# A change to a kernel

A Trainium2 kernel in Tile. Each change is traced through the code before it is run; then its result is given, and at the end why.

## The inputs

From the reference program:

~~~python
kernel_name = 'mk_sandwich_d2_jaxref_r8_1cc07a'
~~~

The reference program's inputs, by name, type and shape:

~~~text
L0_attn_hidden_states: float32 [4, 512, 512]
L0_attn_Wq: float32 [512, 512]
L0_attn_Wkv: float32 [512, 32]
L0_attn_Wo: float32 [512, 512]
L0_ffn_q_scales: float32 [512, 16]
L0_ffn_q_vals: int32 [512, 16, 32]
L0_ffn_bias: float32 [512]
L1_attn_Wq: float32 [4096, 512]
L1_attn_Wkr: float32 [512, 512]
L1_attn_Wdk: float32 [512, 512]
L1_attn_Wupk: float32 [512, 512]
L1_attn_Wupv: float32 [1024, 512]
L1_attn_Wo: float32 [512, 4096]
L1_ffn_w_gate: float32 [8, 170, 64]
L1_ffn_w_up: float32 [8, 170, 64]
L1_ffn_w_down: float32 [8, 64, 170]
~~~

## The kernel

This version passes the check below. Parts that the changes do not touch are left out, as marked.

~~~python
from contextlib import ExitStack, nullcontext
import numpy as np
import concourse.bass as bass
import concourse.tile as tile
from concourse import mybir
from concourse.masks import make_identity
F32 = mybir.dt.float32
F32R = mybir.dt.float32r
F16 = mybir.dt.float16
BF = mybir.dt.bfloat16
I32 = mybir.dt.int32
AF = mybir.ActivationFunctionType
ALU = mybir.AluOpType
AX = mybir.AxisListType
PSUM = bass.MemoryType.PSUM
DRAM = bass.MemoryType.DRAM
B, S, D = 4, 512, 512
NT = B * S // 128
KC = D // 128
# ... lines 20 to 32 left out
def f(ap):
    return ap.bitcast(F32)
class Ctx:
    pass
# ... lines 37 to 43 left out
    c.aps = aps
# ... lines 45 to 58 left out
    c.last_pow = nc.gpsimd.tensor_tensor(rs, ve, c.mhalf, ALU.pow)
# ... lines 60 to 65 left out
        for _ in range(n if self.fine else coarse):
            yield
hop = Hop()
def ln_gen(nc, c, pool, src, name="ln_nm"):
# ... lines 70 to 76 left out
    c.last_pow = nc.gpsimd.tensor_tensor(rs, ve, c.mhalf, ALU.pow)
# ... lines 78 to 82 left out
class Tok:
    def __init__(self, n):
        self.n = n
    def take(self):
        while self.n == 0:
            yield
        self.n -= 1
    def give(self):
        self.n += 1
class Bank:
    def __init__(self, pool, tag, tok):
        self.pool, self.tag, self.tok = pool, tag, tok
    def take(self, shape):
        yield from self.tok.take()
        return self.pool.tile(shape, F32, name=self.tag, tag=self.tag)
    def give(self):
        self.tok.give()
def transpose_gen(nc, c, bank, src, dst_h, dst_l):
    ps = yield from bank.take([128, KC, 128])
    for k in range(KC):
        nc.tensor.transpose(ps[:, k, :], src[:, bass.ts(k, 128)], c.ident)
    yield from hop(1)
    nc.scalar.copy(dst_h, ps)
    yield from hop(2)
    nc.vector.tensor_tensor(dst_l, ps, f(dst_h), ALU.subtract)
    bank.give()
    yield from hop(1, 1)
def mm3_gen(nc, ps, lh, ll, rh, rl, ks, hops=2, stop=True):
    n = len(ks)
    for j, k in enumerate(ks):
        nc.tensor.matmul(ps, lh(k), rh(k), start=(j == 0), stop=False)
        nc.tensor.matmul(ps, lh(k), rl(k), start=False, stop=False)
        nc.tensor.matmul(ps, ll(k), rh(k), start=False, stop=(stop and j == n - 1))
# ... lines 116 to 118 left out
def transpose_split(nc, c, ps_pool, src, dst_h, dst_l):
    ps = ps_pool.tile([128, KC, 128], F32, name="mm", tag="mm")
    for k in range(KC):
        nc.tensor.transpose(ps[:, k, :], src[:, bass.ts(k, 128)], c.ident)
    nc.scalar.copy(dst_h, ps)
    nc.vector.tensor_tensor(dst_l, ps, f(dst_h), ALU.subtract)
def mm3(nc, ps, lh, ll, rh, rl, ks):
    n = len(ks)
    for j, k in enumerate(ks):
        nc.tensor.matmul(ps, lh(k), rh(k), start=(j == 0), stop=False)
        nc.tensor.matmul(ps, lh(k), rl(k), start=False, stop=False)
        nc.tensor.matmul(ps, ll(k), rh(k), start=False, stop=(j == n - 1))
class Gens:
    def __init__(self):
        self.q = []
    def add(self, *gs):
        self.q += gs
    def step(self, n=1):
        for _ in range(n):
            if not self.q:
                return
            g = self.q.pop(0)
            try:
                next(g)
                self.q.append(g)
            except StopIteration:
                pass
    def drain(self):
        while self.q:
# ... lines 148 to 150 left out
class A1:
    def __init__(self, tc, nc, c, aps, o_d, xtp, wqp, P):
        self.tc, self.nc, self.c, self.aps, self.o_d = tc, nc, c, aps, o_d
        self.xtp, self.wqp = xtp, wqp
        self.qsp = [P(name="a1qs" + n, bufs=1, side="right") for n in "ab"]
# ... lines 156 to 160 left out
        self.kp = P(name="a1k", bufs=1)
        self.wp = P(name="a1w", bufs=1)
        self.tmp = P(name="a1tmp", bufs=2)
        self.qp = P(name="a1q", bufs=2)
        self.sm = P(name="a1sm", bufs=6)
        self.dp = P(name="a1d", bufs=16, space=DRAM)
        self.mmp = c.mmp
        self.psS = P(name="a1psS", bufs=3, space=PSUM)
        self.psT = P(name="a1psT", bufs=2, space=PSUM)
        self.psO = P(name="a1psO", bufs=1, space=PSUM)
        self.vx, self.ot = {}, {}
        self.projected = self.exped = self.maxed = self.fronted = self.turn = self.ended = 0
        self.queries = set()
        self.q_d = {}
    def load_x0(self):
        xs = self.op.tile([128, 4, D], F32, name="ot", tag="ot")
        for t in range(4):
            self.nc.sync.dma_start(xs[:, t], self.aps["x"][bass.ts(t, 128), :])
        return {t: xs[:, t] for t in range(4)}
    def raw_x(self, i):
        return self.tmp.tile([128, 512], F32, name="x", tag="x", bufs=2)
    def load_x(self, b, t):
        x = self.tmp.tile([128, D], F32, name="x", tag="x", bufs=2)
        self.nc.sync.dma_start(x, self.aps["x"][bass.ts(b * 4 + t, 128), :])
# ... lines 185 to 191 stand in the diff
        raw = self.pp.tile([128, KC, 128], F32, name="pe", tag="pe1")
        nc.scalar.dma_start(raw, r3(aps["a0_wk"]))
        self.raw = self.pp.tile([128, KC, 512], F32, name="pe", tag="pe0")
        for k in range(KC):
            nc.sync.dma_start(self.raw[:, k], r3(aps["a0_wq"])[:, k])
        nc.sync.dma_start(self.c.mask, aps["c_mask"])
        split(nc, self.wk_h, self.wk_l, raw, nc.vector)
    def setup_wq(self):
        for k in range(KC):
            last = split(self.nc, self.wq_h[:, k], self.wq_l[:, k], self.raw[:, k], self.nc.gpsimd)
        return last
    def setup_consts(self):
        nc, aps, wp = self.nc, self.aps, self.wp
# ... lines 205 to 211 stand in the diff
            self.KS.append(k)
            return last
        last = ks(0)
        with self.tc.issue_after(last.ins):
            for m in range(4):
                q = self.qsp[m // 2].tile([128, 4, 512], F32R, name=f"QS{m}")
                nc.gpsimd.dma_start(q[48:64], aps["c_qs"][0, m])
                nc.gpsimd.dma_start(q[112:128], aps["c_qs"][1, m])
# ... lines 220 to 226 stand in the diff
        if x is None:
            x = {}
            for t in range(2):
                x[t] = self.load_x(b, t)
            yield from hop(8)
        while self.projected < 4 * b:
            yield
        xt_h = self.xtp.tile([128, KC, S], F32R, name="xt_h", tag="xt_h")
        xt_l = self.xtp.tile([128, KC, S], F32R, name="xt_l", tag="xt_l")
        self.xt = xt_h, xt_l
        for t in range(4):
            rs, nm = yield from ln_gen(nc, c, self.sm, x[t])
            xn = self.tmp.tile([128, D], F32, name="xn", tag="xn", bufs=3)
            if 1 and b > 0:
                nc.scalar.activation(xn, x[t], AF.Identity, bias=nm, scale=rs)
            else:
                ln_apply(nc, xn, x[t], rs, nm)
            if t + 2 not in x and t < 2:
                x[t + 2] = self.load_x(b, t + 2)
            yield from hop(2)
# ... lines 247 to 253 stand in the diff
            yield from tok.take()
            ps = mmp.tile([128, S], F32, name="mm", tag="mm")
        yield from mm3_gen(nc, ps, lambda k: self.wk_h[:, k], lambda k: self.wk_l[:, k],
                           lambda k: xt_h[:, k], lambda k: xt_l[:, k], range(KC))
        vt = self.qp.tile([32, S], F32, name="vt", tag="ql")
        nc.scalar.copy(vt, ps[32:64])
        yield
        for two in range(2):
            o = 64 * two
            ks = self.KS[b][:, two]
            nc.scalar.activation(ks[o:o + 48], ps[o:o + 48], AF.Copy, scale=0.25)
            yield from hop(3)
            nc.vector.scalar_tensor_tensor(
                ks[o + 32:o + 48], ps[o + 32:o + 48], 0.25, f(ks[o + 32:o + 48]),
                ALU.mult, ALU.subtract)
            yield
        if spare:
            psv = self.psT.tile([128, 4, 32], F32, name="ptv", tag="pt")
        else:
            tok.give()
            yield from tok.take()
            psv = mmp.tile([128, 4, 32], F32, name="mmv", tag="mm")
        for t in range(4):
            nc.tensor.transpose(psv[:, t], vt[:, bass.ts(t, 128)], c.ident[:32, :32])
# ... lines 278 to 281 left out
        if not spare:
            tok.give()
        self.vx[b] = vx
    def qproj(self, b, m):
        nc = self.nc
        while self.fronted <= b:
            yield
        xt_h, xt_l = self.xt
        yield from self.tok.take()
        ps = self.mmp.tile([128, S], F32, name="mm", tag="mm")
        yield from mm3_gen(nc, ps, lambda k: self.wq_h[:, k, bass.ts(m, 128)],
                           lambda k: self.wq_l[:, k, bass.ts(m, 128)],
                           lambda k: xt_h[:, k], lambda k: xt_l[:, k], range(KC))
        self.projected += 1
        qh = self.qp.tile([128, S], F32R, name="qh", tag="qh")
        nc.scalar.copy(qh, ps)
        yield from hop(2)
        ql = self.qp.tile([128, S], F32R, name="ql", tag="ql")
        nc.vector.tensor_tensor(ql, ps, f(qh), ALU.subtract)
        self.tok.give()
        dh = self.dp.tile([128, S], F32, name="qh_d", tag="qh_d")
        nc.sync.dma_start(dh, f(qh))
        dl = self.dp.tile([128, S], F32, name="ql_d", tag="ql_d")
        nc.sync.dma_start(dl, f(ql))
        self.q_d[b, m] = dh, dl
    def qload(self, b, m):
        nc = self.nc
        while (b, m) not in self.q_d:
            yield
        dh, dl = self.q_d.pop((b, m))
        while self.exped < 32 * (b - 1) + 8 * m + 8:
# ... lines 313 to 315 left out
        for two in range(2):
# ... lines 317 to 320 left out
            if b > 0:
                nc.sync.dma_start(f(self.QS[m][o + 58:o + 59]), self.zero)
        for two in range(2):
            o = 64 * two
            last = nc.sync.dma_start(f(self.QS[m][o + 16:o + 32]), vl[two])
        if m == 3 or b > 0:
            self.c.anchor = last
        self.queries.add((b, m))
    def max_tile(self, b, m, j, q):
        nc = self.nc
        two, pr = j // 4, j % 4
        ks = self.KS[b]
        if j == 0 and q == 0:
            assert (b, m) in self.queries
            self.mn = self.sm.tile([128, 8, 4], F32, name="mn", tag="mn", bufs=2)
        ps = self.psS.tile([128, 512], F32, name="ps", tag="ps")
        qs = self.QS[m][:, pr]
        todo = []
        if q == 0 and j < 4:
            p = ps[:, 256:512].rearrange("p (i t) -> p i t", i=2)
            nc.tensor.matmul(p, qs[:, :128], ks[:, :, :128], start=True, stop=True)
            todo += [(j, 0, p[:, 0]), (j + 4, 0, p[:, 1])]
        qb = q + 1
        p = ps[:, :128 * (qb + 1)]
        nc.tensor.matmul(p, qs[:, bass.ts(qb, 128)], ks[:, two, :128 * (qb + 1)], start=True, stop=True)
        for jj, qb, p in todo + [(j, qb, p)]:
            nk = 128 * (qb + 1)
            jk = self.jp.tile([128, 512], BF, name="jk", tag="jk")
            nc.vector.tensor_tensor_reduce(
                out=jk[:, :nk], in0=p, in1=self.c.mask[:, 384 - 128 * qb:512],
                scale=-1.0, scalar=3e38, op0=ALU.add, op1=ALU.min,
# ... lines 352 to 364 stand in the diff
        self.maxed += 8
    def exp_tile(self, v, q):
        nc, c = self.nc, self.c
        b, m, two, kb = v // 32, v // 8 % 4, v // 4 % 2, v % 4
        qb = kb + q
        if qb > 3:
            return
        ks = self.KS[b][:, two]
        if qb == 3:
            self.exped = v + 1
# ... lines 375 to 378 left out
        if self.u >= 32 * B + 2 and self.turn < 3:
            ps = self.psS.tile([128, 512], F32, name="ps", tag="ps").rearrange("p (h t) -> p h t", h=4)
        else:
            ps = self.psT.tile([128, 4, 128], F32, name="pt", tag="pt")
        nc.tensor.matmul(ps, ks[:, bass.ts(kb, 128)], self.QS[m][:, :, bass.ts(qb, 128)],
                         start=True, stop=True)
        e = self.pe[v][:, :, bass.ts(q, 128)]
# ... lines 386 to 389 left out
    def pv(self, v):
        nc = self.nc
        b, m, two, kb = v // 32, v // 8 % 4, v // 4 % 2, v % 4
        pe = self.pe.pop(v)
        if kb == 0:
            self.po = self.psO.tile([128, S], F32, name="po", tag="po")
        po = self.po
        for hh in range(4):
            nc.tensor.matmul(po[32 * hh:32 * hh + 32, 128 * kb:512], self.vx[b][:, kb, :],
                             pe[:, hh], start=(kb == 0), stop=(kb == 3),
                             tile_position=(0, 32 * hh))
        if kb == 3:
            self.gens.append(self.o_piece(b, m, two, po))
    def o_piece(self, b, m, two, po):
        nc = self.nc
        oxt = self.ox.tile([128, S], F32, name="oxt", tag="oxt")
        nc.scalar.copy(oxt, po)
        yield from hop(2)
        if m == 0 and two == 0:
            self.ot[b] = self.op.tile([128, 4, D], F32, name="ot", tag="ot")
        ot = self.ot[b]
        yield from self.tok.take()
        ps = self.mmp.tile([128, 4, 4, 32], F32, name="mm", tag="mm")
        for t in range(4):
            nc.tensor.transpose(ps[:, t].rearrange("p a b -> p (a b)"), oxt[:, bass.ts(t, 128)], self.c.ident)
        yield
        ri = self.sm.tile([128, 4, 4, 1], F32, name="ri", tag="ri")
        nc.vector.reciprocal(ri, ps[:, :, :, 16:17])
        g = m * 2 + two
        nc.vector.tensor_tensor(
            ot[:, :, bass.ts(g, 64)].rearrange("p t (h d) -> p t h d", d=16),
            ps[:, :, :, 0:16], ri.to_broadcast([128, 4, 4, 16]), ALU.mult)
        self.tok.give()
        if g == 7 and b < B - 1:
# ... lines 424 to 430 stand in the diff
        self.tok = Tok(2)
        self.bank = Bank(self.mmp, "mm", self.tok)
        x = self.load_x0()
        self.setup()
        fr = self.front(0, x)
        while True:
            n = self.c.__dict__.get("last_pow")
            next(fr)
            self.npow = getattr(self, "npow", 0) + (self.c.__dict__.get("last_pow") is not n)
            if self.npow == 4:
                break
        with self.tc.issue_after(self.c.last_pow.ins):
            last = self.setup_wq()
        with self.tc.issue_after(last.ins if 0 else self.c.last_pow.ins):
# ... lines 445 to 454 stand in the diff
        for b in range(1, B):
            yield from self.front(b, None)
            for m in range(4):
                yield from self.qproj(b, m)
    def loads(self):
        for b in range(1, B):
            for m in range(4):
                yield from self.qload(b, m)
# ... lines 463 to 468 left out
    def run(self, extra):
        LAG = 12
        total = 32 * B
        self.gens += [self.projections(), self.loads()]
        for u in range(total + LAG + 1):
# ... lines 474 to 478 left out
            for s in range(4):
                if s == 0 and j == 0:
                    mn = self.mn
                if s == 1 and j == 0 and 0 < u <= total:
                    self.gens.append(self.max_end((i - 1) % 4, mn))
# ... lines 484 to 491 left out
                        self.pv(v - 2)
                        self.pv(v - 1)
                self.slot()
        while self.gens:
            self.slot()
class A2:
    def __init__(self, tc, nc, c, aps, a1, o_d, x2_d, xt_d, v_d, wk_d, wv_d, P):
        self.tc, self.nc, self.c, self.aps, self.a1 = tc, nc, c, aps, a1
# ... lines 500 to 515 stand in the diff
    def products(self):
        nc, aps, wp, tok = self.nc, self.aps, self.wp, self.tok
# ... lines 518 to 524 stand in the diff
        yield from load(wd, lambda k: aps["a1_wdk"][bass.ts(k, 128), :])
        for cb in range(3):
            up = [wp.tile([128, KC, 512], F32R, name="up_" + e, tag="w0_" + e) for e in "hl"]
# ... lines 528 to 534 stand in the diff
                yield from mm3_gen(nc, ps, lambda k: wd[0][:, k, bass.ts(i, 128)],
                                   lambda k: wd[1][:, k, bass.ts(i, 128)],
                                   lambda k: up[0][:, k], lambda k: up[1][:, k], range(KC))
                if cb > 0:
                    h, l = self.hl()
                    nc.scalar.copy(h, ps)
                    yield from hop(2)
                    nc.vector.tensor_tensor(l, ps, f(h), ALU.subtract)
                    tok.give()
                    for e, t in enumerate((h, l)):
# ... lines 545 to 547 left out
                for q in range(2):
                    h, l = self.hl()
                    hv, lv = (t.rearrange("p (g a k r) -> p g a k r", g=4, a=2, k=2) for t in (h, l))
                    for kind, src in enumerate((raw, ps)):
                        sv = src[:, bass.ts(q, 256)].rearrange("p (g a r) -> p g a r", g=4, a=2)
                        nc.scalar.copy(hv[:, :, :, kind, :], sv)
                        yield from hop(1)
                        nc.vector.tensor_tensor(lv[:, :, :, kind, :], sv, f(hv[:, :, :, kind, :]),
                                                ALU.subtract)
                    for e, t in enumerate((h, l)):
                        nc.sync.dma_start(
                            self.wk_d[e][4 * q:4 * q + 4, :, i, :].rearrange("g p d -> p g d"),
                            f(t.rearrange("p (g d) -> p g d", g=4)))
                    yield
# ... lines 562 to 572 stand in the diff
            pair = []
            for e in range(2):
                tag = ("xt_", "wq_")[hf] + "hl"[e]
                t = pool.tile([128, KC, 512], F32R, name="wv_" + "hl"[e], tag=tag)
                self.nc.sync.dma_start(f(t), self.wv_d[e][hf])
                pair.append(t)
                yield
            wv.append(pair)
        self.wv = wv
    def setup(self):
# ... lines 583 to 711 stand in the diff
            yield
        for hf in range(2):
            wh, wl = self.wv[hf]
# ... lines 715 to 721 stand in the diff
            bank.give()
            for i, e in enumerate((h, l)):
# ... lines 724 to 736 stand in the diff
    r = tmp.tile([128, S], F32, name="rp_b", tag="rp_b")
    nc.vector.tensor_tensor(r[0:64], ps[64:128], sin[0:64], ALU.mult)
    nc.vector.tensor_tensor(r[64:128], ps[0:64], sin[64:128], ALU.mult)
    eng.tensor_tensor(a, a, r, ALU.add)
    nc.scalar.copy(dst_h, a)
    eng.tensor_tensor(dst_l, a, f(dst_h), ALU.subtract)
def phase_b(tc, nc, c, aps, xt_d, wk_d, v_d, acc, xp, P, tern, tail):
    if True:
        tmp = P(name="bt", bufs=1)
# ... lines 746 to 755 left out
        sm = P(name="bsm", bufs=8)
        psS = P(name="bS", bufs=3, space=PSUM)
        psT = P(name="bT", bufs=2, space=PSUM)
        psO = P(name="bO", bufs=1, space=PSUM)
        mmp = c.mmp
        W = {}
        X = {}
# ... lines 763 to 765 left out
        def load_w(which, g, j):
            h = 4 * g + j
            pool = wqp if which == "q" else wop
            src = aps["a1_wq"][h] if which == "q" else aps["a1_wo"][h]
            wh = pool.tile([128, 512], F32R, name="w_h", tag="w_h")
            wl = pool.tile([128, 512], F32R, name="w_l", tag="w_l")
            nc.gpsimd.dma_start(wh, src)
            raw = raws.tile([128, 512], F32, name="raw", tag="raw")
            nc.sync.dma_start(raw, src)
            nc.gpsimd.tensor_tensor(wl, raw, f(wh), ALU.subtract)
            W[which, h] = wh, wl
        def load_x(u):
            b = u % 4
            xh = xp["h"].tile([128, KC, S], F32R, name="xh", tag="xh")
            xl = xp["l"].tile([128, KC, S], F32R, name="xl", tag="xl")
            nc.sync.dma_start(f(xh), xt_d[0][b])
            last = nc.sync.dma_start(f(xl), xt_d[1][b])
            X[u] = xh, xl
            return last
        def load_kv(u):
            g, b = u // 4, u % 4
            ts = []
            for i, nm in enumerate(("vh", "vl")):
                t = kvp.tile([128, 4, 128], F32R, name=nm, tag=nm)
                nc.sync.dma_start(f(t), v_d[i][b][g])
                ts.append(t)
            KV[u] = ts
        def load_wk(g):
            W["k", g] = []
            for i, nm in enumerate(("wk_h", "wk_l")):
                t = wkp.tile([128, 512], F32R, name=nm, tag=nm)
                nc.sync.dma_start(f(t), wk_d[i][g])
                W["k", g].append(t)
        def kproj(u):
            wh, wl = W["k", u // 4]
            xh, xl = X[u]
            ps = mmp.tile([128, S], F32, name="mm", tag="mm")
# ... lines 803 to 807 left out
        def qproj(u, j):
            h = 4 * (u // 4) + j
            wh, wl = W["q", h]
            xh, xl = X[u]
            ps = mmp.tile([128, S], F32, name="mm", tag="mm")
            mm3(nc, ps, lambda k: wh[:, bass.ts(k, 128)], lambda k: wl[:, bass.ts(k, 128)],
                lambda k: xh[:, k], lambda k: xl[:, k], range(KC))
            qh = qp.tile([128, S], F32R, name="qh", tag="qh")
            ql = qp.tile([128, S], F32R, name="ql", tag="ql")
            rope(nc, tmp, qh, ql, ps, cosq, sinq, nc.vector if u < 1 else nc.gpsimd)
            Q[u, j] = qh, ql
        PS = {}
        def score(u, qb, j):
# ... lines 821 to 823 left out
            ps = psS.tile([128, 512], F32, name="ps", tag="ps")
            qs = bass.ts(qb, 128)
            s = sp.tile([128, 512], F32, name="s", tag="s")
            mn = sm.tile([128, 1], F32, name="mn", tag="mn")
            if qb == 0:
                hl = ps.rearrange("p (i t) -> p i t", i=4)[:, 0:2]
# ... lines 830 to 847 left out
        O = {}
        PT = {}
        def trans(u, qb, kb):
            pt = psT.tile([128, 4, 128], F32, name="pt", tag="pt")
# ... lines 852 to 858 left out
        def pv(u, qb, kb):
# ... lines 860 to 862 left out
                O[u, qb] = psO.tile([128, 4, 128], F32, name="po", tag="po")
            po = O[u, qb]
# ... lines 865 to 876 left out
            y = mmp.tile([128, D], F32, name="mm", tag="mm")
# ... lines 878 to 885 left out
        first = xp["h"].tile([128, 4, 512], F32, name="first", tag="xh")
# ... lines 887 to 894 left out
        for j in range(4):
            wh, wl = (wqp.tile([128, 512], F32R, name="w_" + e, tag="w_" + e) for e in "hl")
# ... lines 897 to 899 left out
        for j in range(4):
            qproj(0, j)
        for j in range(4):
            load_w("o", 0, j)
        tern.after = load_x(1).ins
        load_kv(1)
        expand = tern.expand()
        pvq = []
        tg = None
        for p in range(NU * 16 + 12):
# ... lines 910 to 921 left out
            if u >= NU - 1 and p >= 16 * NU - 16:
                if tg is None:
# ... lines 924 to 927 left out
            if j == 1 and u + 1 < NU:
                qproj(u + 1, qb)
# ... lines 930 to 935 left out
            todo, pvq = pvq, []
            G1 = G - 1
            if 0 <= G1 < NU * 4 and j <= G1 % 4:
                trans(G1 // 4, G1 % 4, j)
                pvq.append((G1 // 4, G1 % 4, j))
            for t in todo:
                pv(*t)
            G2 = G - 2
            if j == 3 and 0 <= G2 < NU * 4:
                oproj(G2 // 4, G2 % 4)
        for _ in tg:
            pass
HF = 1360
OT = 11
# ... lines 950 to 983 stand in the diff
            v = self.src[i].rearrange("s p e -> s (p e)").rearrange("s (j a b) -> s j a b", j=8, a=n_in)
            for ii in range(8):
                for k in range(8):
                    sg = SIGN[k ^ ii, ii, k]
                    with self.tc.issue_after(self.after):
                        self.nc.sync.dma_start(
                            self.m_d[i][n_in * ii:n_in * ii + n_in, n_out * k:n_out * k + n_out],
                            v[0 if sg > 0 else 1, k ^ ii])
                    yield
class C:
    def __init__(self, tc, nc, c, aps, acc, x2_d, m_d, sc, out, xp, P):
        self.nc, self.c, self.acc, self.x2_d, self.m_d, self.sc, self.out = nc, c, acc, x2_d, m_d, sc, out
        self.xp = xp
        self.ft = P(name="cft", bufs=1, side="right")
        self.sm = P(name="csm", bufs=3, side="right")
        self.X = {}
    def front(self, b):
        mmp = self.c.mmp
        nc, c, sm = self.nc, self.c, self.sm
        xh = self.xp["h"].tile([128, KC, S], F32R, name="xh", tag="xh")
        xl = self.xp["l"].tile([128, KC, S], F32R, name="xl", tag="xl")
        bank = Bank(mmp, "mm", Tok(1))
        for t in range(4):
            x = self.ft.tile([128, D], F32, name="x", tag="x")
            nc.sync.dma_start(x, self.x2_d[bass.ts(b * 4 + t, 128), :])
            a = self.acc[:, b * 4 + t]
            rs, nm = yield from ln_gen(nc, c, sm, a)
            tt = self.ft.tile([128, D], F32, name="an_t", tag="an_t")
            nc.scalar.activation(tt, a, AF.Identity, bias=nm, scale=rs)
            nc.gpsimd.tensor_tensor(a, tt, x, ALU.add)
            yield from hop(2)
            rs, nm = yield from ln_gen(nc, c, sm, a)
            xn = self.ft.tile([128, D], F32, name="xn", tag="xn")
            ln_apply(nc, xn, a, rs, nm)
            yield from hop(1)
            ts = bass.ts(t, 128)
            yield from transpose_gen(nc, c, bank, xn, xh[:, :, ts], xl[:, :, ts])
        self.X[b] = xh, xl
    def run(self, P):
        nc, c, sc, sm = self.nc, self.c, self.sc, self.sm
        wp = P(name="cw", bufs=1)
        tmp = P(name="ct", bufs=2)
# ... lines 1026 to 1028 left out
        su = sm.tile([128, 1], F32, name="su", bufs=1)
        nc.vector.tensor_tensor(su, sc[:, 1:2], sc[:, 2:3], ALU.mult)
        W = {}
        for o in range(OT):
            r = min(128, HF - 128 * o)
            for i, nm in enumerate(("wg", "wu")):
                t = wp.tile([128, KC, 128], F32R, name=f"{nm}{o}")
# ... lines 1036 to 1038 left out
        for o in range(OT):
            r = min(128, HF - 128 * o)
            t = wp.tile([128, D], F32R, name=f"wd{o}")
            nc.sync.dma_start(f(t[:r]), self.m_d[2][128 * o:128 * o + r, :])
            wd.append(t)
        def gateup(b, o):
            xh, xl = self.X[b]
            r = min(128, HF - 128 * o)
            pss = []
            for i in range(2):
# ... lines 1049 to 1053 left out
                pss.append(ps)
            sl = tmp.tile([128, S], F32, name="sl", tag="sl")
            nc.scalar.activation(sl[:r], pss[0][:r], AF.Silu, scale=sc[:r, 0:1])
            hf = tmp.tile([128, S], F32, name="hf", tag="hf")
            nc.vector.scalar_tensor_tensor(hf[:r], pss[1][:r], su[:r], sl[:r], ALU.mult, ALU.mult)
            hh = hp.tile([128, S], F32R, name=f"hh{o}")
            hl = hp.tile([128, S], F32R, name=f"hl{o}")
            nc.scalar.copy(hh[:r], hf[:r])
            nc.vector.tensor_tensor(hl[:r], hf[:r], f(hh[:r]), ALU.subtract)
            return hh, hl
        def down(b, t, hs):
            ps = (c.mmp, dnp)[t % 2].tile([128, D], F32, name="mm", tag="mm")
            for o in range(OT):
                r = min(128, HF - 128 * o)
                hh, hl = hs[o]
                nc.tensor.matmul(ps, hh[:r, bass.ts(t, 128)], wd[o][:r], start=(o == 0), stop=False)
                nc.tensor.matmul(ps, hl[:r, bass.ts(t, 128)], wd[o][:r], start=False, stop=(o == OT - 1))
            rs, nm = ln_small(nc, c, sm, ps)
            x4 = tmp.tile([128, D], F32, name="x4", tag="x4")
            if b * 4 + t < NT - 1:
                nc.scalar.activation(x4, ps, AF.Identity, bias=nm, scale=rs)
                nc.gpsimd.tensor_tensor(x4, x4, self.acc[:, b * 4 + t], ALU.add)
                nc.sync.dma_start(self.out[bass.ts(b * 4 + t, 128), :], x4)
                return
            for h, q in enumerate((nc.sync, nc.scalar)):
                cs = bass.ts(h, 256)
                nc.scalar.activation(x4[:, cs], ps[:, cs], AF.Identity, bias=nm, scale=rs)
                nc.vector.tensor_tensor(x4[:, cs], x4[:, cs], self.acc[:, b * 4 + t, cs], ALU.add)
                q.dma_start(self.out[bass.ts(b * 4 + t, 128), cs], x4[:, cs])
        for b in range(B):
            fr = self.front(b + 1) if b + 1 < B else iter(())
            hs = []
            for o in range(OT):
                hs.append(gateup(b, o))
                for _ in range(5):
                    next(fr, None)
            for _ in fr:
                pass
            for t in range(4):
                down(b, t, hs)
def mega(tc, nc, aps, out):
    with ExitStack() as top:
        def pools(es):
            def P(**k):
                if k.get("space") is not DRAM:
                    k["reuse_waits"] = "tile"
                return es.enter_context(tc.tile_pool(**k))
            return P
        P = pools(top)
        cp = P(name="const", bufs=1)
        dp = P(name="dram", bufs=1, space=DRAM)
        c = make_consts(tc, nc, cp, aps)
        c.mmp = P(name="mm", bufs=2, space=PSUM)
        sc = cp.tile([128, 3], F32, name="sc")
        x2_d = dp.tile([B * S, D], F32, name="x2_d")
        o_d = [dp.tile([S, D], F32, name=f"o_d{b}") for b in range(B)]
        xt_d = [[dp.tile([128, KC, S], F32, name=f"xt{i}{b}") for b in range(B)] for i in range(2)]
        v_d = [[dp.tile([8, 128, 4, 128], F32, name=f"v{i}{b}") for b in range(B)] for i in range(2)]
        wk_d = [dp.tile([8, 128, KC, 128], F32, name=f"wk_d{i}") for i in range(2)]
        wv_d = [[dp.tile([128, KC, 512], F32, name=f"wv_d{i}{hf}") for hf in range(2)] for i in range(2)]
        m_d = [dp.tile([512, HF] if i < 2 else [HF, 512], F32, name=f"m_d{i}") for i in range(3)]
        tern = Tern(tc, nc, aps, m_d, sc)
        with ExitStack() as e1:
            P1 = pools(e1)
# ... lines 1118 to 1129 stand in the diff
            acc = P3(name="acc", bufs=1, side="right").tile([128, NT, D], F32, name="acc")
            xp = {e: P3(name="x" + e, bufs=2, side="right") for e in "hl"}
            pc = C(tc, nc, c, aps, acc, x2_d, m_d, sc, out, xp, P3)
            with ExitStack() as eb:
                phase_b(tc, nc, c, aps, xt_d, wk_d, v_d, acc, xp, pools(eb), tern,
                        pc.front(0))
            with ExitStack() as ec:
                pc.run(pools(ec))
def rne12(x):
# ... lines 1139 to 1141 left out
def shape_consts():
# ... lines 1143 to 1151 left out
    qs = np.zeros((32, 16, 512), np.float32)
    for qb in range(4):
        on = (t // 128 == qb)
        qs[:, 2 * qb] = sh[:, None] * on
        qs[:, 2 * qb + 1] = slo[:, None] * on
    aq = (-sl[:, None].astype(np.float64) * (t % 128 - 64)[None, :])
    ah = rne12(aq.astype(np.float32))
    qs[:, 8] = ah
    qs[:, 9] = (aq - ah).astype(np.float32)
    for qb in range(4):
        qs[:, 11 + qb] = np.where((t // 128 == qb) & (t % 128 < 64), NEG, 0.0)
    inv = (1.0 / 10000.0 ** (np.arange(0, 128, 2, dtype=np.float32) / 128)).astype(np.float32)
    fr = np.outer(np.arange(512, dtype=np.float32), inv).astype(np.float32)
    cos, sin = np.cos(fr).T.astype(np.float32), np.sin(fr).T.astype(np.float32)
    sc = np.float32(1.0) / np.sqrt(np.float32(128))
    c["c_cosq"] = np.concatenate([cos, cos]) * sc
    c["c_sinq"] = np.concatenate([-sin, sin]) * sc
    one, zero = np.ones_like(cos[:32]), np.zeros_like(cos[:32])
    c["c_cosk"] = np.concatenate([cos[:32], one] * 2)
    c["c_sink"] = np.concatenate([-sin[:32], zero, sin[:32], zero])
    c["c_qs"] = np.ascontiguousarray(qs.reshape(4, 4, 2, 16, 512).transpose(2, 0, 3, 1, 4))
# ... lines 1173 to 1180 left out
def layout(inp):
# ... lines 1182 to 1184 left out
    a["x"] = C(g["L0_attn_hidden_states"].reshape(B * S, D))
# ... lines 1186 to 1207 left out
def kernel(**inputs):
# ... lines 1209 to 1212 left out
    aps = {n: nc.dram_tensor("in_" + n, a.shape, mybir.dt.from_np(a.dtype), kind="ExternalInput").ap()
# ... lines 1214 to 1219 left out
~~~

## The check

Each version is built for the chip and then run in the instruction-level simulator with its race detector on. The run must end, and the outputs must be finite and agree with the reference within bounds. A version can fail by a data race, a semaphore race, a deadlock, NaN or inf, wrong values, a read of memory that it has not written, or a refusal by the build. The simulator fills memory that was never written with NaN and refuses most reads of bytes that still belong to an earlier tile. Tile gives a tile its slot at its first write; tiles of one tag take their slots in the order in which the code first writes them, while other ready work may be reordered; a deadlock over slots is found when the kernel is built.

## Change 1, to the kernel above

~~~diff
--- before.py
+++ after.py
@@ -185,7 +185,7 @@
         return x
     def setup(self):
         nc, aps, P = self.nc, self.aps, self.wqp
-        self.wk_h = self.wp.tile([128, KC, 128], F32R, name="wk_h")
+        self.wk_h = self.wp.tile([128, KC, 128], F32R, name="wk_h", tag="wk_h")
         self.wk_l = self.wp.tile([128, KC, 128], F32R, name="wk_l")
         self.wq_h = P.tile([128, KC, 512], F32R, name="wq_h", tag="wq_h")
         self.wq_l = P.tile([128, KC, 512], F32R, name="wq_l", tag="wq_l")
@@ -205,7 +205,7 @@
         self.KS = []
         self.QS = []
         def ks(i):
-            k = (self.kp if i == B - 1 else wp).tile([128, 2, 512], F32R, name=f"KS{i}")
+            k = (self.kp if i == B - 1 else wp).tile([128, 2, 512], F32R, name=f"KS{i}", tag=f"KS{i}")
             nc.gpsimd.memset(f(k), 0.0)
             for two in range(2):
                 last = nc.gpsimd.dma_start(k[48 + 64 * two:64 + 64 * two, two], aps["c_ks"])
@@ -220,7 +220,7 @@
                 self.QS.append(q)
             for i in range(1, B):
                 ks(i)
-            self.zero = f(self.KS[0][64:68, 0, :])
+            self.zero = f(self.KS[B - 1][64:68, 0, :])
     def front(self, b, x):
         nc, c = self.nc, self.c
         mmp, tok = self.mmp, self.tok
@@ -247,7 +247,9 @@
             ts = bass.ts(t, 128)
             yield from transpose_gen(nc, c, self.bank, xn, xt_h[:, :, ts], xt_l[:, :, ts])
         self.fronted = b + 1
-        spare = b == 0 and 1
+        spare = b == 0
+        if spare:
+            yield from self.qproj(0, 0)
         if spare:
             ps = self.psO.tile([128, S], F32, name="po", tag="po")
         else:
@@ -352,13 +354,11 @@
                 accum_out=self.mn[:, jj, qb:qb + 1])
     def max_end(self, m, mn):
         nc = self.nc
-        yield from self.tok.take()
-        pm = self.mmp.tile([32, 128], F32, name="mm", tag="mm")
+        pm = self.psS.tile([32, 128], F32, name="ps", tag="ps")
         nc.tensor.transpose(pm, mn.rearrange("p a b -> p (a b)"), self.c.ident)
         yield
         mt = self.sm.tile([32, 128], F32R, name="mt", tag="mt", bufs=2)
         nc.scalar.copy(mt, pm)
-        self.tok.give()
         for two in range(2):
             r = 64 * two + 58
             nc.scalar.dma_start(f(self.QS[m][r:r + 1]), f(mt[16 * two:16 * two + 16]))
@@ -424,7 +424,7 @@
             nc.gpsimd.dma_start(self.o_d[b].rearrange("(t p) d -> p t d", p=128), ot)
         if g == 7:
             self.ended = b + 1
-    def begin(self, tern):
+    def begin(self):
         self.gens = []
         self.mn = None
         self.pe = {}
@@ -445,10 +445,10 @@
             self.setup_consts()
         for _ in fr:
             pass
-        tern()
         for m in range(4):
-            for _ in self.qproj(0, m):
-                pass
+            if m > 0:
+                for _ in self.qproj(0, m):
+                    pass
             for _ in self.qload(0, m):
                 pass
     def projections(self):
@@ -500,16 +500,14 @@
         self.o_d, self.x2_d, self.xt_d, self.v_d = o_d, x2_d, xt_d, v_d
         self.wk_d, self.wv_d = wk_d, wv_d
         self.wp = P(name="a2w", bufs=1)
-        self.tmp = P(name="a2tmp", bufs=2)
-        self.op = P(name="a2o", bufs=2)
+        self.tmp = P(name="a2tmp", bufs=4)
+        self.op = P(name="a2o", bufs=3)
         self.sm = P(name="a2sm", bufs=6)
         self.mmp = c.mmp
         self.tok = a1.tok
-        self.ld = Tok(1)
-        self.th = Tok(2)
+        self.pairs = Tok(3)
         self.wv = None
-        self.ready = False
-        self.late = None
+        self.made = self.ready = False
     def hl(self):
         return (self.a1.qp.tile([128, 512], F32R, name="e_h", tag="qh"),
                 self.a1.qp.tile([128, 512], F32R, name="e_l", tag="ql"))
@@ -518,7 +516,7 @@
         wd = [wp.tile([128, KC, 512], F32R, name="wd_" + e, tag="wo_" + e) for e in "hl"]
         def load(dst, src):
             for k in range(KC):
-                raw = self.tmp.tile([128, 512], F32, name="raw", tag="x1", bufs=2)
+                raw = self.tmp.tile([128, 512], F32, name="raw", tag="A")
                 nc.sync.dma_start(raw, src(k))
                 yield from hop(8)
                 split(nc, dst[0][:, k], dst[1][:, k], raw, nc.gpsimd)
@@ -528,7 +526,7 @@
             yield from load(up, lambda k: aps["a1_wup"][bass.ts(k, 128), bass.ts(cb, 512)])
             for i in range(KC):
                 if cb == 0:
-                    raw = self.tmp.tile([128, 512], F32, name="kr", tag="xn", bufs=3)
+                    raw = self.tmp.tile([128, 512], F32, name="kr", tag="B")
                     nc.sync.dma_start(raw, aps["a1_wkr"][bass.ts(i, 128), :])
                 yield from tok.take()
                 ps = self.mmp.tile([128, 512], F32, name="mm", tag="mm")
@@ -562,11 +560,12 @@
                 tok.give()
     def weights(self):
         yield from self.products()
+        self.made = True
         yield from self.setup()
         self.ready = True
     def load_wv(self):
         a1 = self.a1
-        while a1.projected < 4 * B:
+        while a1.projected < 4 * B or not self.made:
             yield
         wv = []
         for hf, pool in enumerate((a1.xtp, a1.wqp)):
@@ -583,129 +582,86 @@
         nc, c, aps, wp = self.nc, self.c, self.aps, self.wp
         self.b0 = wp.tile([2, 512], F32R, name="b0")
         self.one = wp.tile([2, 128], F32R, name="one")
-        raw = self.tmp.tile([2, 512], F32, name="x2", tag="x2", bufs=2)
+        raw = self.tmp.tile([2, 512], F32, name="x2", tag="A")
         for i in range(2):
             nc.sync.dma_start(raw[i:i + 1], aps["f0_b"])
         nc.vector.tensor_scalar(self.one, c.ident[0:2], 0.0, 1.0, ALU.mult, ALU.add)
         yield from hop(8)
-        hi = self.tmp.tile([2, 512], F32R, name="b0h", tag="x2", bufs=2)
+        hi = self.tmp.tile([2, 512], F32R, name="b0h", tag="A")
         split(nc, hi, self.b0, raw, nc.gpsimd)
         nc.scalar.copy(self.b0[0:1], f(hi[0:1]))
         self.wo_h = wp.tile([128, KC, 512], F32R, name="wo_h", tag="wo_h")
         self.wo_l = wp.tile([128, KC, 512], F32R, name="wo_l", tag="wo_l")
         for k in range(KC):
-            raw = self.tmp.tile([128, 512], F32, name="xn1", tag="xn", bufs=3)
+            raw = self.tmp.tile([128, 512], F32, name="xn1", tag="B")
             nc.sync.dma_start(raw, r3(aps["a0_wo"])[:, k])
             yield from hop(6)
             split(nc, self.wo_h[:, k], self.wo_l[:, k], raw, nc.gpsimd)
         self.w0_h = wp.tile([128, KC, 512], F32R, name="w0_h", tag="w0_h")
         self.w0_l = wp.tile([128, KC, 512], F32R, name="w0_l", tag="w0_l")
         for k in range(KC):
-            qv = self.tmp.tile([128, 512], I32, name="x1", tag="x1", bufs=2)
+            qv = self.tmp.tile([128, 512], I32, name="x1", tag="A")
             nc.sync.dma_start(qv, aps["f0_q"][bass.ts(k, 128), :])
-            qs = self.tmp.tile([128, 512], F32, name="xn1", tag="xn", bufs=3)
+            qs = self.tmp.tile([128, 512], F32, name="xn1", tag="B")
             nc.sync.dma_start(qs, aps["f0_s"][bass.ts(k, 128), :])
             yield from hop(6)
-            w = self.tmp.tile([128, 512], F32, name="x2", tag="x2", bufs=2)
+            w = self.tmp.tile([128, 512], F32, name="x2", tag="A")
             nc.vector.scalar_tensor_tensor(w, qv, -128.0, qs, ALU.add, ALU.mult)
             yield from hop(2)
             split(nc, self.w0_h[:, k], self.w0_l[:, k], w, nc.gpsimd)
-    def add_norm(self, y, x, bank, o, new_xn):
+    def add_norm(self, y, x, bank, o, xn):
         nc, c = self.nc, self.c
         rs, shift = yield from ln_gen(nc, c, self.sm, y, "shift")
-        o = o()
         nc.vector.scalar_tensor_tensor(o, y, rs, x, ALU.mult, ALU.add)
         bank.give()
         yield from hop(6)
         rs, nm = yield from ln_gen(nc, c, self.sm, o)
-        xn = new_xn()
         nc.scalar.activation(xn, o, AF.Identity, bias=nm, scale=rs)
         yield from hop(2, 4)
-        return o, xn, shift
-    def room(self, b, t):
-        a1 = self.a1
-        new = lambda tag, bufs: lambda name=tag: self.tmp.tile([128, D], F32, name=name, tag=tag, bufs=bufs)
-        r = Ctx()
-        if b < B - 1:
-            r.bank = a1.bank
-            r.xr, r.x1, r.x2 = new("xr", 2), new("x1", 2), new("x2", 2)
-            r.n1 = r.n2 = new("xn", 3)
-            r.th = self.th
-            def pair(name):
-                yield from self.th.take()
-                return (self.op.tile([128, KC, 128], F32R, name=name + "h", tag="oth"),
-                        self.op.tile([128, KC, 128], F32R, name=name + "l", tag="otl"))
-            r.pair = pair
-            r.hl = lambda hf: self.hl()
-            return r
-        pool, tag = ((self.mmp, "mm"), (a1.psT, "pt"), (a1.psT, "pt"), (a1.psO, "po"))[t]
-        r.bank = Bank(pool, tag, Tok(1))
-        own = (new("xr", 2), new("x2", 2))[t // 2]("late_a"), (new("x1", 2), new("xn", 3))[t // 2]("late_b")
-        r.xr = r.n1 = r.x2 = lambda: own[0]
-        r.x1 = r.n2 = lambda: own[1]
-        if self.late is None:
-            self.late = Tok(1)
-            self.spare = new("xn", 3)("late_h"), new("po_ot", 1)("late_l")
-        held = []
-        def pair(name):
-            while self.th.n == 0 and self.late.n == 0:
-                yield
-            r.th = self.th if self.th.n else self.late
-            yield from r.th.take()
-            if r.th is self.th:
-                th, tl = (self.op.tile([128, KC, 128], F32R, name=name + e, tag="ot" + e) for e in "hl")
-            else:
-                th, tl = (e.bitcast(F32R).rearrange("p (k d) -> p k d", k=KC) for e in self.spare)
-            held[:] = th, tl
-            return th, tl
-        r.pair = pair
-        r.hl = lambda hf: ([e.rearrange("p k d -> p (k d)") for e in held] if hf
-                           else [e.bitcast(F32R) for e in own])
-        return r
+        return shift
+    def pair(self):
+        yield from self.pairs.take()
+        return [self.op.tile([128, KC, 128], F32R, name="p" + e, tag="p" + e) for e in "hl"]
     def post(self, b, t):
-        nc, c = self.nc, self.c
+        nc, c, a1 = self.nc, self.c, self.a1
         T = b * 4 + t
         last = b == B - 1
-        if not last:
-            yield from self.ld.take()
-        while not self.ready or self.a1.ended <= b:
-            yield
-        r = self.room(b, t)
-        bank = r.bank
+        while not self.ready or a1.ended <= b:
+            yield
         if last:
-            ot = self.a1.ot[b][:, t]
-            xr = r.xr()
-            nc.sync.dma_start(xr, self.aps["x"][bass.ts(T, 128), :])
+            pool, tag = ((self.mmp, "mm"), (a1.psT, "pt"), (a1.psT, "pt"), (a1.psO, "po"))[t]
+            bank = Bank(pool, tag, Tok(1))
         else:
-            ot = self.tmp.tile([128, D], F32, name="po_ot", tag="po_ot", bufs=1)
+            bank = a1.bank
+        x, y1 = (self.tmp.tile([128, D], F32, name=n, tag=n) for n in "AB")
+        out = nc.sync if last else nc.gpsimd
+        out.dma_start(x, self.aps["x"][bass.ts(T, 128), :])
+        if last:
+            ot = a1.ot[b][:, t]
+        else:
+            ot = y1
             nc.gpsimd.dma_start(ot, self.o_d[b][bass.ts(t, 128), :])
-            xr = r.xr()
-            with self.tc.issue_after(c.last_pow.ins):
-                nc.gpsimd.dma_start(xr, self.aps["x"][bass.ts(T, 128), :])
             yield from hop(10, 1)
-        th, tl = yield from r.pair("ot")
+        th, tl = yield from self.pair()
         yield from transpose_gen(nc, c, bank, ot, th, tl)
         y = yield from bank.take([128, D])
         yield from mm3_gen(nc, y, lambda k: th[:, k], lambda k: tl[:, k],
                            lambda k: self.wo_h[:, k], lambda k: self.wo_l[:, k], range(KC))
-        r.th.give()
-        x1, xn, s1 = yield from self.add_norm(y, xr, bank, r.x1, r.n1)
-        if not last:
-            self.ld.give()
-        th, tl = yield from r.pair("x1")
-        yield from transpose_gen(nc, c, bank, xn, th, tl)
+        self.pairs.give()
+        s1 = yield from self.add_norm(y, x, bank, y1, x)
+        th, tl = yield from self.pair()
+        yield from transpose_gen(nc, c, bank, x, th, tl)
         y = yield from bank.take([128, D])
         yield from mm3_gen(nc, y, lambda k: th[:, k], lambda k: tl[:, k],
                            lambda k: self.w0_h[:, k], lambda k: self.w0_l[:, k], range(KC), stop=False)
         nc.tensor.matmul(y, self.one, self.b0, start=False, stop=True)
-        r.th.give()
-        x2, xn, s2 = yield from self.add_norm(y, x1, bank, r.x2, r.n2)
-        out = nc.sync if last else nc.gpsimd
-        xh, xl = yield from r.pair("x2")
-        yield from transpose_gen(nc, c, bank, xn, xh, xl)
+        self.pairs.give()
+        s2 = yield from self.add_norm(y, y1, bank, x, y1)
+        xh, xl = yield from self.pair()
+        yield from transpose_gen(nc, c, bank, y1, xh, xl)
         nc.gpsimd.tensor_tensor(s2, s1, s2, ALU.add)
-        nc.gpsimd.tensor_scalar(x2, x2, s2, None, ALU.add)
-        out.dma_start(self.x2_d[bass.ts(T, 128), :], x2)
+        nc.gpsimd.tensor_scalar(x, x, s2, None, ALU.add)
+        out.dma_start(self.x2_d[bass.ts(T, 128), :], x)
         for i, e in enumerate((xh, xl)):
             out.dma_start(self.xt_d[i][b][:, :, bass.ts(t, 128)], f(e))
         while self.wv is None:
@@ -715,7 +671,8 @@
             ps = yield from bank.take([128, 512])
             yield from mm3_gen(nc, ps, lambda k: xh[:, k], lambda k: xl[:, k],
                                lambda k: wh[:, k], lambda k: wl[:, k], range(KC))
-            h, l = r.hl(hf)
+            h, l = (e.rearrange("p k d -> p (k d)") for e in (xh, xl)) if hf else (
+                e.bitcast(F32R) for e in (y1, x))
             nc.scalar.copy(h, ps)
             yield from hop(2)
             nc.vector.tensor_tensor(l, ps, f(h), ALU.subtract)
@@ -724,13 +681,12 @@
                 nc.sync.dma_start(
                     self.v_d[i][b][4 * hf:4 * hf + 4, :, t, :].rearrange("g p d -> p g d"),
                     f(e.rearrange("p (g d) -> p g d", g=4)))
-        r.th.give()
+        self.pairs.give()
     def posts(self):
-        todo = [(b, t) for b in range(B - 1) for t in range(4)]
-        def stream():
-            while todo:
-                yield from self.post(*todo.pop(0))
-        return [stream(), stream()] + [self.post(B - 1, t) for t in range(4)]
+        def stream(t):
+            for b in range(B):
+                yield from self.post(b, t)
+        return [stream(t) for t in range(4)]
 def rope(nc, tmp, dst_h, dst_l, ps, cos, sin, eng):
     a = tmp.tile([128, S], F32, name="rp_a", tag="rp_a")
     nc.vector.tensor_tensor(a, ps, cos, ALU.mult)
@@ -950,34 +906,45 @@
 class Tern:
     def __init__(self, tc, nc, aps, m_d, sc):
         self.tc, self.nc, self.aps, self.m_d, self.sc = tc, nc, aps, m_d, sc
-        self.src, self.codes = [], []
-    def compute(self, tp, dp, psp):
-        nc, sc = self.nc, self.sc
-        ones = tp.tile([128, 128], F32, name="ones")
+        self.src = []
+    def make(self, a1, dp):
+        nc, sc, wp = self.nc, self.sc, a1.wp
+        while a1.exped < 96:
+            yield
+        small = lambda name, n=1: a1.sm.tile([128, n], F32, name=name, tag=name, bufs=1)
+        ones = f(wp.tile([128, KC, 128], F32R, name="ones", tag="wk_h")[:, 0])
         nc.vector.memset(ones, 1.0)
+        tile_ = lambda name, i: wp.tile([128, 2, 512], F32R, name=name, tag=f"KS{i}").rearrange(
+            "p a b -> p (a b)")[:, :680]
         for i, nm in enumerate(("f1_g", "f1_u", "f1_d")):
-            w = tp.tile([128, 680], F32, name="tw", tag="tw", bufs=3)
+            w = f(tile_("tw", 0))
             nc.sync.dma_start(w, self.aps[nm])
-            ab = tp.tile([128, 680], F32, name="tab", tag="tab", bufs=3)
-            s1 = tp.tile([128, 1], F32, name="s1", tag="s1", bufs=3)
+            yield from hop(8)
+            ab = f(tile_("tab", 1))
+            s1 = small("s1")
             nc.scalar.activation(ab, w, AF.Abs, accum_out=s1)
-            ps = psp.tile([128, 1], F32, name="ps", tag="ps")
+            yield from hop(3)
+            yield from a1.tok.take()
+            ps = a1.mmp.tile([128, 1], F32, name="mm", tag="mm")
             nc.tensor.matmul(ps, ones, s1, start=True, stop=True)
+            yield from hop(1)
             nc.vector.tensor_scalar(sc[:, i:i + 1], ps, 1.0 / (128 * 680), None, ALU.mult)
-            hs = tp.tile([128, 1], F32, name="hs", tag="hs", bufs=3)
+            a1.tok.give()
+            hs, nh = small("hs"), small("nh")
             nc.vector.tensor_scalar(hs, sc[:, i:i + 1], 0.5, None, ALU.mult)
-            nh = tp.tile([128, 1], F32, name="nh", tag="nh", bufs=3)
             nc.vector.tensor_scalar(nh, sc[:, i:i + 1], -0.5, None, ALU.mult)
+            yield
             nc.vector.tensor_scalar(ab, w, hs, None, ALU.is_gt)
-            tpm = tp.tile([128, 2, 680], F32R, name="tpm", tag="tpm", bufs=3)
-            nc.vector.scalar_tensor_tensor(tpm[:, 1], w, nh, ab, ALU.is_lt, ALU.subtract)
-            nc.vector.tensor_scalar(tpm[:, 0], f(tpm[:, 1]), -1.0, None, ALU.mult)
+            yield
+            neg = tile_("tneg", 2)
+            nc.vector.scalar_tensor_tensor(neg, w, nh, ab, ALU.is_lt, ALU.subtract)
+            yield
+            pos = tile_("tpos", 0)
+            nc.vector.tensor_scalar(pos, f(neg), -1.0, None, ALU.mult)
             self.src.append(dp.tile([2, 128, 680], F32, name=f"t_d{i}"))
-            self.codes.append(tpm)
-    def store(self, c):
-        for src, tpm in zip(self.src, self.codes):
-            with self.tc.issue_after(c.anchor.ins):
-                self.nc.sync.dma_start(src.rearrange("s p e -> p s e"), f(tpm))
+            for k, t in enumerate((pos, neg)):
+                nc.sync.dma_start(self.src[i][k], f(t))
+            yield
     def expand(self):
         for i in range(3):
             n_in, n_out = (64, 170) if i < 2 else (170, 64)
@@ -1118,12 +1085,10 @@
             xtp = P1(name="xt", bufs=1, side="right")
             wqp = P1(name="wq", bufs=1, side="right")
             a1 = A1(tc, nc, c, aps, o_d, xtp, wqp, P1)
-            with ExitStack() as et:
-                tp = pools(et)(name="tern", bufs=1, side="right")
-                a1.begin(lambda: tern.compute(tp, dp, a1.psS))
-                tern.store(c)
+            a1.begin()
             a2 = A2(tc, nc, c, aps, a1, o_d, x2_d, xt_d, v_d, wk_d, wv_d, P1)
-            start = {4: [a2.weights()], 5: [a2.load_wv()], 6: a2.posts()}
+            start = {12: [a2.weights()], 13: [a2.load_wv()], 14: a2.posts(),
+                     108: [tern.make(a1, dp)]}
             a1.run(lambda u: start.get(u, []))
         with ExitStack() as e3:
             P3 = pools(e3)
~~~

### Trace

1. Hunks in order.
 - `setup`: tag `wk_h`. `ks`: tags `KS{i}`. `self.zero` moves from `KS[0]` to `KS[B - 1]`.
 - `front`: `qproj(0, 0)` runs inside front(0), before the K projection.
 - `max_end`: PSUM tile moves from `mm` (with token) to `psS` tag `ps`.
 - `begin`: no tern call; the qproj loop skips m = 0.
 - A2: `tmp` has 4 buffers, tags A and B; `op` has 3, tags `ph`/`pl`; `Tok(3)` for pairs; `made`.
 - `products`/`setup`: raws go to A and B. `add_norm`, `post`, `posts`: in-place tiles, four streams, `room` gone.
 - Tern: `make` replaces `compute` and `store`, using `KS0..2`, `wk_h` and `mm`. `mega`: start times 12, 13, 14, 108.

2. `self.zero = f(self.KS[B - 1][64:68, 0, :])`. Are these bytes zero? `memset(f(k), 0.0)` covers the tile. The constant DMA writes rows 48:64 of two = 0 and 112:128 of two = 1. front writes `ks[o:o + 48]`, so rows 0:48 of two = 0 and 64:112 of two = 1. Rows 64:68 of two = 0 stay zero. The list has index 3 because `for i in range(1, B): ks(i)` precedes. Shape 4x512 is unchanged. Front(3)'s writes touch other bytes.

3. `yield from self.qproj(0, 0)`: are wq_h and xt written in code before it? `begin` steps `fr` until the fourth pow and then calls `setup_wq`. Could one `next` run past the fourth pow into qproj? Each t ends with transpose_gen's `yield from hop(1, 1)`, whose coarse count is 1, so the generator stops there at the latest. `self.fronted = b + 1` stands before the call, so `while self.fronted <= b` passes. The mm token is free after `bank.give()`. `projected` reaches 1 here and 4 after m = 1..3. qload(0, 0) finds `q_d[0, 0]`. `vt` takes a `ql` slot of two; the earlier ql is released by its DMA, coded before. Closed.

4. `pm = self.psS.tile([32, 128], ...)` without a token: can the three `ps` slots block? Each max tile is freed by its DVE reduce, pm by `nc.scalar.copy(mt, pm)`. That copy needs an `mt` slot of two, freed by DMAs into QS row 58, which wait on max matmuls and other work coded earlier. The `mn` tile has two buffers; tile k+1's first write needs k-1's transpose, long coded. No edge leads from an occupant's release to a later first write of `ps`. The transpose writes PSUM from TensorE and ScalarE reads it: legal.

5. Space. Before: x1 2, xn 3, x2 2, xr 2, po_ot 1 = 10 x 2048 = 20480, plus op 2 x 2 x 2048 = 8192, total 28672 bytes. After: 8 x 2048 = 16384 plus 3 x 2 x 2048 = 12288, total 28672. The growth is three [128, 1] tiles in `a1.sm`. The tern pool is gone.

6. `products` and `setup` with A and B: at most two A tiles are live together (`raw`/`hi`, or `qv`/`w`), against four slots. `kr` in B is read within its own i. Then `self.made = True` precedes `setup`, and load_wv waits on it as well as on `projected`, so `wv_d` is written in code before it is read.

7. Post, slots. Four streams each hold one A and one B: four slots each. A stream's next post allocates after its earlier post is fully coded. Values: o_d goes to y1, x to x. First add_norm: `o` = y1 = y*rs + x, and xn overwrites x after that read. y1's transposes as `ot` were coded before. Second: o = x = y*rs + y1, then xn = y1. `tensor_scalar(x, x, s2...)` follows the activation that reads x. x then goes to x2_d. For hf = 0, h = y1 and l = x: y1's transposes and x's DMA are coded earlier, and Tile orders these. For hf = 1, h and l are xh and xl, written after both matmul groups and the xt_d DMAs. Unpacking two-element generators works, and the views are [128, 512].

8. Pair tokens: three, each given after the reading matmuls are coded; three slots of ph and pl. Does a stream hold one pair while taking another? No: each give precedes the next take. The third pair is held through `while self.wv is None`, yet load_wv needs only projections and products, which take no pairs, and a waiting post holds no mm token. No cycle.

9. If tag `shift` in `a2sm` had only the pool's six buffers: four streams can want s1 and s2, eight tiles. Which release frees a slot? Among any six unreleased tiles at most four are s1, so at least two are s2, and such a stream's `tensor_tensor(s2, s1, s2)` can run. It needs only work of other tags. The stuck shift feeds nothing but that final add. Other ready work may pass it. Closed.

10. Last batch, t = 0: `Bank(self.mmp, "mm", Tok(1))` beside Tok(2) on two slots makes a third mm tile possible while batch 2 streams still run. Does an occupant's release depend on the third? A transposing occupant's copy into ph is coded earlier than the newcomer's copy, since the gens are stepped in turn with equal hops. An accumulating occupant is released by LayerNorm work and one DVE operation, or for a value product by a ScalarE copy and one DVE operation, into a slot already owned. The third tile waits and then enters. The psT and psO banks are idle then, as `ended` is 4.

11. `Tern.make`: it waits for `a1.exped < 96` to end. At `exped` = 96 the scores of v = 0..95 (batches 0..2) are coded; `qload` uses the same counter to reuse QS. Are KS0..KS2 read later? Max tiles run ahead of exp and are in batch 3, and zero is now in KS3. Is wk_h still needed? front(3) must have written KS3 for batch 3's max tiles, and `assert (b, m) in self.queries` holds there, so the last wk_h matmul is coded. Closed.

12. Inside make, KS0 carries w, then pos. First trip: `neg` reads w and is w's last reader; pos is first written after it. Second trip: the w DMA waits for pos's store, coded before. ab is KS1, neg is KS2, [:, :680] of 1024. neg = (w < -h) - (w > h), pos = -neg, stored as src[0] = pos, src[1] = neg, as the old tpm order. `ones` and s1 are fp32 views; the matmul writes [128, 1] in an mm tile under a token, and VectorE evacuates it before `give`. The single-buffer s1, hs and nh have all reads coded before the next trip.

13. Consumers: `expand` reads `self.src` in phase_b, after `while self.gens: self.slot()` has emptied make. `sc` is read in C later still. `codes` and `store` have no printed user left; `anchor` merely stays set. Start 108 falls inside the run of 141 trips.

14. No fault is found. The riskiest new access is reusing KS0 for `tw` while zero rows are still wanted; `self.zero = f(self.KS[B - 1]...)` and the `exped` wait close it. The remaining risk is slot order under four streams and left-out lines of the LayerNorm helper. The forecast is a pass.

Verdict before the run: it passes the check (chance of passing: 80 in 100).

### Result

The version passed the check. It also gave the right result on a Trainium2 chip.

## Why change 1 passed

A near version produced NaN or inf:

~~~text
NonfiniteError: wv_d01_96 has 262144 nan elements, 100%
~~~

From that version to this one:

~~~diff
--- before.py
+++ after.py
@@ -508,5 +508,5 @@
         self.pairs = Tok(3)
         self.wv = None
-        self.ready = False
+        self.made = self.ready = False
     def hl(self):
         return (self.a1.qp.tile([128, 512], F32R, name="e_h", tag="qh"),
@@ -561,9 +561,10 @@
     def weights(self):
         yield from self.products()
+        self.made = True
         yield from self.setup()
         self.ready = True
     def load_wv(self):
         a1 = self.a1
-        while a1.projected < 4 * B:
+        while a1.projected < 4 * B or not self.made:
             yield
         wv = []
~~~

The easiest place to break is `load_wv`. `mega` now starts `a2.weights()` at 12 and `a2.load_wv()` at 13, while `projected` counts only attention projections. Nothing ties that count to `products`, which make the weights in `wv_d`. In the passing version `while a1.projected < 4 * B or not self.made:` holds the loads back, and `self.made = True` comes only after `yield from self.products()`. So every product store stands in the code before `self.nc.sync.dma_start(f(t), self.wv_d[e][hf])`, and Tile, which tracks accesses as the code issues them, can order the read after the write.

The near version differs only in lacking `made`. Its message, `wv_d01_96 has 262144 nan elements, 100%`, fits: `name=f"wv_d{i}{hf}"` gives i = 0, hf = 1, and 128 x 4 x 512 = 262144, one whole tile. The loads were issued once `projected` reached 16, before that half was made. That it was the `cb` = 2 round is likely; the store lines are left out. The NaN fill of unwritten memory is the check's rule; the ordering comes from the code. `self.made`, rather than `ready`, also avoids a needless wait for `setup`.

The trace in hindsight. Step 6 decided it: it names `made` and says `wv_d` is written before it is read, though the store lines are left out. Step 9 has a false clause: "feeds nothing but that final add". `s2` is also read by `nc.gpsimd.tensor_scalar(x, x, s2, None, ALU.add)`, whose x goes to `x2_d` and is later reused as `l`. Step 9 also rests on the left-out body of `ln_gen` for the tag and slots, and step 10 on a guess of "equal hops". The pass settles for this build that the shift tiles and the third `mm` user do not deadlock. No second fault was named.

To carry over. When a change moves the start of a producer and its consumer as separate generators, check that the consumer's wait counts the producer's own completion, not the progress of other work that used to finish later.
